# A change to a kernel

A Trainium2 kernel in raw Bass. Each change is traced through the code before it is run; then its result is given, and at the end why.

## The inputs

From the reference program:

~~~python
kernel_name = 'mk_adaln_d2_jaxref_r8_1b7aad'
~~~

The reference program's inputs, by name, type and shape:

~~~text
L0_attn_x: float32 [2, 1024, 128]
L0_attn_Wq: float32 [128, 128]
L0_attn_Wk: float32 [128, 128]
L0_attn_Wv: float32 [128, 128]
L0_ffn_cn_w1: float32 [128, 128]
L0_ffn_cn_b1: float32 [128]
L0_ffn_cn_w2: float32 [128, 64]
L0_ffn_cn_b2: float32 [64]
L0_ffn_cn_w3: float32 [64, 32]
L0_ffn_cn_b3: float32 [32]
L0_ffn_cn_w4: float32 [32, 1]
L0_ffn_cn_b4: float32 [1]
L0_ffn_gc_w1: float32 [128, 64]
L0_ffn_gc_b1: float32 [64]
L0_ffn_gc_w2: float32 [64, 32]
L0_ffn_gc_b2: float32 [32]
L0_ffn_gc_w3: float32 [32, 1]
L0_ffn_gc_b3: float32 [1]
L0_ffn_adaptive_range: float32 [1]
L0_c: float32 [2, 128]
L0_wmod: float32 [128, 768]
L1_attn_norm_w: float32 [2, 128]
L1_attn_in_proj_w: float32 [2, 512, 128]
L1_attn_conv_w: float32 [2, 256, 4]
L1_attn_conv_b: float32 [2, 256]
L1_attn_x_proj_w: float32 [2, 40, 256]
L1_attn_dt_w: float32 [2, 256, 8]
L1_attn_dt_b: float32 [2, 256]
L1_attn_A_log: float32 [2, 256, 16]
L1_attn_Dp: float32 [2, 256]
L1_attn_out_w: float32 [2, 128, 256]
L1_ffn_ln_gamma: float32 [128]
L1_ffn_ln_beta: float32 [128]
L1_ffn_router_w: float32 [128, 8]
L1_ffn_gate_up_w: float32 [8, 128, 1024]
L1_ffn_down_w: float32 [8, 512, 128]
L1_ffn_shared_gate_up_w: float32 [128, 256]
L1_ffn_shared_down_w: float32 [128, 128]
L1_c: float32 [2, 128]
L1_wmod: float32 [128, 768]
~~~

## The kernel

This version passes the check below. Parts that the changes do not touch are left out, as marked.

~~~python
from contextlib import ExitStack
from itertools import count
import numpy as np
import concourse.bass as bass
from concourse import mybir
F32 = mybir.dt.float32
BF16 = mybir.dt.bfloat16
U32 = mybir.dt.uint32
ALU = mybir.AluOpType
ACT = mybir.ActivationFunctionType
AX_X = mybir.AxisListType.X
P = 128
NB = 2
S = 1024
D = 128
TOK = NB * S
NT = TOK // P
TB = S // P
CH = 512
NC = TOK // CH
H, HD = 16, 8
BH = NB * H
DI, DS, DTR, KW = 256, 16, 8, 4
NBLK = DI // P
NL = 2
E, FF = 8, 512
FB = FF // P
EPS = 1e-5
BETA = 0.6
SHAPES = {}
_keys = count()
class Track:
    def __init__(self, ctx, nc, engine, name):
        self.engine = engine
        self.sem = ctx.enter_context(nc.semaphore(f"done_{name}"))
        self.n = 0
        self.key = next(_keys)
        self.seen = {}
    def __call__(self, instruction):
        instruction.then_inc(self.sem, 1)
        self.n += 1
        return (self.sem, self.n, self.key)
    def need(self, *marks):
        for mark in marks:
            if mark is None:
                continue
            sem, n, key = mark
            if self.seen.get(key, 0) < n:
                self.engine.wait_ge(sem, n)
                self.seen[key] = n
    def last(self):
        return (self.sem, self.n, self.key) if self.n else None
class Arrival:
    def __init__(self, ctx, nc, name):
        self.sem = ctx.enter_context(nc.semaphore(name))
        self.n = 0
        self.key = next(_keys)
    def __call__(self, instruction):
        instruction.then_inc(self.sem, 16)
        self.n += 16
    def mark(self):
        return (self.sem, self.n, self.key)
class Event:
    def __init__(self, ctx, nc, name, engine, before=0, credit=32):
        self.sem = ctx.enter_context(nc.semaphore(name))
        self.credit = credit
        engine.sem_inc(self.sem, credit - before)
    def __call__(self, instruction, by=1):
        instruction.then_inc(self.sem, by)
        return instruction
    def wait(self, engine, count):
        engine.wait_ge(self.sem, count + self.credit)
class Banks:
    def __init__(self, tensors):
        self.tensors = tensors
        self.free = [()] * len(tensors)
        self.at = 0
    def take(self, writer):
        k = self.at % len(self.tensors)
        self.at += 1
        writer.need(*self.free[k])
        return k, self.tensors[k]
    def release(self, k, *marks):
        self.free[k] = marks
def build(nc, A, out):
    ctx = ExitStack()
    with ctx:
        V = Track(ctx, nc, nc.vector, "vector")
        S_ = Track(ctx, nc, nc.scalar, "scalar")
        G = Track(ctx, nc, nc.gpsimd, "gpsimd")
        T = Track(ctx, nc, nc.tensor, "tensor")
        Q = Track(ctx, nc, nc.sync, "sync")
        K = Kernel(nc, ctx, A, out, V, S_, G, T, Q)
# ... lines 94 to 100 left out
class Kernel:
    def __init__(self, nc, ctx, A, out, V, S_, G, T, Q):
        self.nc, self.ctx, self.A, self.out = nc, ctx, A, out
        self.V, self.S, self.G, self.T, self.Q = V, S_, G, T, Q
        self.tracks = (V, S_, G, T)
        self.serial = 0
    def sb(self, scope, name, shape, dt=F32):
        return scope.enter_context(self.nc.sbuf_tensor(name, shape, dt))
    def banks(self, scope, name, n, dt=F32):
        return Banks([scope.enter_context(self.nc.psum_tensor(f"{name}{k}", [P, CH], dt)) for k in range(n)])
    def settle(self):
        for t in self.tracks + (self.Q,):
            t.need(*[o.last() for o in self.tracks])
# ... lines 114 to 118 left out
        self.N = sb("normed", [P, NT, D])
# ... lines 120 to 122 left out
        self.stat = sb("bn_parts", [P, NT, 6])
        self.mv = sb("mean_var", [P, NT, 2])
        self.ve = sb("var_eps", [P, NT])
        self.rs = sb("rstd", [P, NT])
# ... lines 127 to 131 left out
        self.mrow = [sb(f"mod_row{l}", [P, NB, 6, D]) for l in range(2)]
# ... lines 133 to 146 left out
    def modulation(self):
        nc, V, S_, T = self.nc, self.V, self.S, self.T
        with ExitStack() as scope:
# ... lines 150 to 187 left out
            self.settle()
    def gate(self, g, n):
        nc, V = self.nc, self.V
        sign, size = self.gtmp[:, 0:n], self.gtmp[:, D:D + n]
        V.need(V.last())
        V(nc.vector.tensor_scalar(sign, g, 0.0, 2.0, ALU.is_ge, ALU.mult))
        m = V(nc.vector.tensor_scalar(size, g, -1.0, None, ALU.mult))
        V.need(m)
        m = V(nc.vector.tensor_tensor(size, size, g, ALU.max))
        V.need(m)
        m = V(nc.vector.tensor_scalar(size, size, 0.25, None, ALU.max))
        V.need(m)
        return V(nc.vector.scalar_tensor_tensor(out=g, in0=sign, scalar=-1.0, in1=size, op0=ALU.add, op1=ALU.mult))
    def rstd(self, src, scale, *marks):
        nc, G = self.nc, self.G
        G.need(self.m_half, *marks)
        a = G(nc.gpsimd.tensor_scalar(self.ve[:], src, scale, EPS, ALU.mult, ALU.add))
        G.need(a)
        return G(nc.gpsimd.tensor_tensor(self.rs[:], self.ve[:], self.half[:], ALU.pow))
    def layer_norm(self, src, *marks):
        nc, V = self.nc, self.V
        V.need(*marks)
        for t in range(NT):
            m = V(nc.vector.bn_stats(self.stat[:, t, :], src[:, t, :]))
        V.need(m)
        for t in range(NT):
            m = V(nc.vector.bn_aggr(self.mv[:, t, :], self.stat[:, t, :]))
        r = self.rstd(self.mv[:, :, 1], 1.0, m)
        V.need(m, r)
        return [V(nc.vector.tensor_scalar(self.N[:, t, :], src[:, t, :], self.mv[:, t, 0:1],
                                          self.rs[:, t:t + 1], ALU.subtract, ALU.mult)) for t in range(NT)]
    def turn(self, ring, marks, scale, bias, extra=(), to=None):
        nc, S_, T, V = self.nc, self.S, self.T, self.V
        done = []
# ... lines 222 to 242 left out
    def attention(self):
        nc, A, V, S_, G, T, Q = self.nc, self.A, self.V, self.S, self.G, self.T, self.Q
        with ExitStack() as scope:
            sb = lambda n, s, d=F32: self.sb(scope, n, s, d)
            parts = nc.dram_tensor("qk_parts", (2, 3, BH, HD, S), BF16, kind="Internal").ap()
# ... lines 248 to 255 left out
            NS = 4
# ... lines 257 to 267 left out
            KR, KM = 96, 99
# ... lines 269 to 333 left out
            sc1 = scope.enter_context(nc.psum_tensor("score_q", [P, 2, CH], F32))
            sc2 = scope.enter_context(nc.psum_tensor("score_k", [P, 2, 2, CH], F32))
            avp = scope.enter_context(nc.psum_tensor("av_ps", [P, 2, CH], F32))
# ... lines 337 to 347 left out
            ND = 12
            ORDER = ("EBEBBQBEBEBOBQTBEBEBDBQBEBEBBQB", "EBEBBQBEBEBBQTBEBEBBQBEBEBOBQDB")
            SC = float(HD) ** -0.5
            class Ring:
                PAIR = 2 * (2 * TB + 1)
                base, p = -33, 0
                def step(self):
                    g, bank = self.base + self.p, (self.p + self.odd) % 2
                    self.p += 1
                    ring_read.wait(nc.tensor, g - 1)
                    return g, bank
                def enter(self, base, odd):
                    self.base, self.p, self.odd = base, 0, odd
                def here(self):
                    return self.base + self.p
            ring = Ring()
            def load(h, s):
                s2_mm.wait(nc.sync, 8 * (h - 3))
                for i in range(3):
                    loaded[s](nc.sync.dma_start(kp[s][24 * i:24 * i + 24, :],
                                                parts[1][:, bass.ds(h, 1)].rearrange("p a d t -> (p a) d t")), 16)
                    for j in range(3):
                        loaded[s](nc.sync.dma_start(qp[s][24 * i + 8 * j:24 * i + 8 * j + 8, :],
                                                    parts[0][i, bass.ds(h, 1)].rearrange("a d t -> (a d) t")), 16)
            def max_score(h, s, turn, j):
                if j == 0:
                    loaded[s].wait(nc.tensor, 16 * ND * (turn + 1))
                    split.wait(nc.vector, 5 * (h - 1))
                qt, kh = j // 2, j % 2
                g, bank = ring.step()
                ring_mm(nc.tensor.matmul(sc1[:, bank, :], qp[s][0:KR, qt * P:(qt + 1) * P],
                                         kp[s][0:KR, kh * CH:(kh + 1) * CH], start=True, stop=True))
                ring_mm.wait(nc.vector, g + 1)
                ring_read(nc.vector.tensor_reduce(mx[s % 2][:, qt, kh:kh + 1], sc1[:, bank, :], AX_X, ALU.max))
            def max_part(h, s, k, start):
                z, o = mx[s % 2], ms[s % 2]
                if k:
                    split.wait(nc.vector, 5 * h + k)
                else:
                    ring_read.wait(nc.vector, start)
                    ring_mm.wait(nc.vector, start)
                split((lambda: nc.vector.tensor_reduce(nm[:], z[:], AX_X, ALU.max, negate=True),
                       lambda: nc.vector.tensor_copy(o[:, 0, :], nm[:]),
                       lambda: nc.vector.tensor_tensor(nr[:], nm[:], o[:, 0, :], ALU.subtract),
                       lambda: nc.vector.tensor_copy(o[:, 1, :], nr[:]),
                       lambda: nc.vector.tensor_tensor(o[:, 2, :], nr[:], o[:, 1, :], ALU.subtract))[k]())
            def max_turn(h, s, turn):
# ... lines 395 to 399 left out
                ring_mm.wait(nc.vector, g + 1)
                max_in[(s - 2) % NS].wait(nc.vector, 48 * ((turn if s >= 2 else turn - 1) + 1))
                ring_read(nc.vector.tensor_copy(mt[s % 2][:], mtp[0:3 * TB, :]))
                ring_read.wait(nc.sync, g + 1)
# ... lines 404 to 407 left out
            def put_v(h, s):
                av_mm.wait(nc.gpsimd, 4 * (h - 1))
                v_put(nc.gpsimd.tensor_copy(va[s % 2][:, :, 16 * (s % 2):16 * (s % 2) + HD],
                                            vt[:, bass.ds(h, 1), :, :].rearrange("p a k d -> p (a k) d")))
# ... lines 412 to 425 left out
            def av_quad(h, s, u, pair):
                if u == 0:
                    v_put.wait(nc.tensor, h + 1)
                if s % 2 == 0 and u % 2 == 0:
                    divided.wait(nc.tensor, 2 * pair - 1 + u // 2)
                exped.wait(nc.tensor, 8 * h + 2 * u + 2)
                for j in range(4):
                    mm = nc.tensor.matmul(avp[32 * j:32 * j + 32, u // 2, :], va[s % 2][:, 4 * (u % 2) + j, :],
                                          pt[u % 2][:, j, :], start=(s % 2 == 0 and u % 2 == 0),
                                          stop=(s % 2 == 1 and u % 2 == 1))
                av_mm(mm)
            def av_evac(h, qh, pair):
                av_mm.wait(nc.scalar, 4 * h + 2 * qh + 2)
                out_mm.wait(nc.scalar, 2 * pair - 1 + qh)
                av_out(nc.scalar.activation(ot[qh][:], avp[:, qh, :], ACT.Copy))
            def out_rows(qh):
                return avp[:, qh, 0:P].rearrange("p (k c) -> p k c", c=32)
            def out_turn(pair, qh):
                av_out.wait(nc.tensor, 2 * pair + 1 + qh)
                for k in range(4):
                    mm = nc.tensor.matmul(out_rows(qh)[:, k, :], ot[qh][:, k * P:(k + 1) * P], sel[:],
                                          start=True, stop=True)
                out_mm(mm)
            def divide(pair, qh):
                res = out_rows(qh).rearrange("p k (a c) -> p k a c", a=2)
                divided.wait(nc.vector, 2 * pair - 1 + qh)
                out_mm.wait(nc.vector, 2 * pair + 1 + qh)
                recips(nc.vector.reciprocal(rc[qh][:], res[:, :, :, HD]))
                recips.wait(nc.vector, 2 * pair + 1 + qh)
                divided(nc.vector.tensor_tensor(
                    ox[:, bass.ds(2 * pair + 2, 2), 4 * qh:4 * qh + 4, :].rearrange("p a k d -> p k a d"),
                    res[:, :, :, 0:HD], rc[qh][:][:, :, :, None].to_broadcast([P, 4, 2, HD]), ALU.mult))
# ... lines 458 to 503 left out
            LOOPS = BH // NS - 1
# ... lines 505 to 531 left out
    def coupling(self):
        nc, A, V, S_, G, T, Q = self.nc, self.A, self.V, self.S, self.G, self.T, self.Q
        with ExitStack() as scope:
# ... lines 535 to 560 left out
            U = self.HT
# ... lines 562 to 575 left out
            for i, dst in ((1, g1), (2, g2), (3, g3)):
                k, ps = ring.take(T)
                n = dst.shape[0]
                w = wlast["gc"][:] if i == 3 else wt["gc", i][:]
                mm = T(nc.tensor.matmul(ps[0:n, 0:NB], w, src[:], start=True, stop=True))
                S_.need(mm)
                if i < 3:
                    m = S_(nc.scalar.activation(dst[:], ps[0:n, 0:NB], ACT.Gelu, bias=bs["gc", i][:],
                                                scale=1.0 / S if i == 1 else 1.0))
                else:
                    m = S_(nc.scalar.activation(dst[:], ps[0:n, 0:NB], ACT.Tanh, bias=blast["gc"][:], scale=0.5))
                ring.release(k, m)
                T.need(m)
                src = dst
            V.need(m)
            m = V(nc.vector.tensor_scalar(beta[:], g3[:], rng[:], 0.7, ALU.mult, ALU.mult))
            V.need(m)
            m = V(nc.vector.tensor_scalar(beta[:], beta[:], 0.1, None, ALU.add))
            V.need(m)
            ready = [(ht[c],) for c in range(NC)]
            turned = [None] * NC
            stages = ((1, D, h1), (2, D // 2, h2), (3, D // 4, h3), (4, P, cp))
            for cycle in range(3):
                marks = [None] * NC
                for i, n, dst in stages:
                    for c in range(NC):
                        cs = slice(c * CH, (c + 1) * CH)
                        src = U[:, cs] if i == 1 else stages[i - 2][2][c][:]
                        w = wlast["cn"] if i == 4 else wt["cn", i]
                        k, ps = ring.take(T)
                        T.need(*(ready[c] if i == 1 else (marks[c],)))
                        mm = T(nc.tensor.matmul(ps[0:n, :], w[:], src, start=True, stop=True))
                        S_.need(mm)
                        if i < 4:
                            marks[c] = S_(nc.scalar.activation(dst[c][:], ps[0:n, :], ACT.Gelu, bias=bs["cn", i][:]))
                        else:
                            marks[c] = S_(nc.scalar.activation(dst[c][:], ps[0:n, :], ACT.Tanh,
                                                               bias=blast["cn"][:], scale=0.5))
                        ring.release(k, marks[c])
                for c in range(NC):
                    cs = slice(c * CH, (c + 1) * CH)
                    b = c // 2
                    k, ps = ring.take(T)
                    mm = T(nc.tensor.matmul(ps[:], twist[:], U[:, cs], start=True, stop=True))
                    V.need(marks[c])
                    m = V(nc.vector.tensor_scalar(cp[c][:], cp[c][:], alpha[:], beta[:, b:b + 1], ALU.mult, ALU.add))
                    V.need(m, mm)
                    m = V(nc.vector.tensor_tensor(cp[c][:], ps[:], cp[c][:], ALU.mult))
                    ring.release(k, m)
                    V.need(m)
                    m = V(nc.vector.tensor_tensor(U[:, cs], U[:, cs], cp[c][:], ALU.add))
                    ready[c] = (m,)
                    S_.need(m)
            for c in range(NC):
                cs = slice(c * CH, (c + 1) * CH)
                b = c // 2
                S_.need(*ready[c])
                m = S_(nc.scalar.activation(h1[c][:], U[:, cs], ACT.Copy, scale=self.mcol[0][:, 5, b:b + 1]))
                T.need(m)
                k, ps = ring.take(T)
                for j in range(4):
                    mm = nc.tensor.transpose(ps[:, j * P:(j + 1) * P], h1[c][:, j * P:(j + 1) * P], self.ident[:])
                mm = T(mm)
                V.need(mm)
                xc = self.X[:, 4 * c:4 * c + 4, :].rearrange("p k d -> p (k d)")
                m = V(nc.vector.tensor_tensor(xc, xc, ps[:], ALU.add))
                ring.release(k, m)
            self.settle()
    def mod_rows(self, dst, src, l, shift, marks):
        nc, V, G = self.nc, self.V, self.G
        done = []
        for b, (eng, e) in enumerate(((V, nc.vector), (G, nc.gpsimd))):
            ts = slice(b * TB, (b + 1) * TB)
            eng.need(self.m_row, *marks[ts])
            row = lambda i: self.mrow[l][:, b, i:i + 1, :].to_broadcast([P, TB, D])
            m = eng(e.tensor_tensor(dst[:, ts, :], src[:, ts, :], row(shift + 1), ALU.mult))
            eng.need(m)
            done += [eng(e.tensor_tensor(dst[:, ts, :], dst[:, ts, :], row(shift), ALU.add))] * TB
        return done
    def mamba(self):
        nc, A, V, S_, G, T, Q = self.nc, self.A, self.V, self.S, self.G, self.T, self.Q
        with ExitStack() as scope:
            sb = lambda n, s, d=F32: self.sb(scope, n, s, d)
            R2 = 2 * DS
            in_w = Arrival(scope, nc, "in_mamba")
            def load(name, shape, src, dt=F32):
                t = sb(name, shape, dt)
                in_w(nc.sync.dma_start(t[:], src))
                return t
            nw = load("norm_w", [P, NL], A["norm_w"])
            cb = load("conv_b", [P, NL, NBLK], A["conv_b"])
            dp = load("d_skip", [P, NL, NBLK], A["Dp"])
            am = load("a_log", [P, NL, NBLK, DS], A["A_log"])
            ow = load("out_w", [P, NBLK, NL, D], A["out_wT"])
            rowsel = load("row_ident", [3 * R2, R2], A["k_rows"])
            iw = sb("in_w", [P, NL, 2 * DI])
            csb = [sb(f"c_row{s}", [P, S]) for s in range(2)]
            cw = [csb[0][:].rearrange("p (j e) -> p j e", j=KW), sb("tap_w", [P, KW, DI])[:]]
            xw = sb("x_proj_w", [P, NBLK, NL, 3 * R2 + DTR])
            LOW = slice(3 * R2, 3 * R2 + DTR)
            dtw = sb("dt_w", [3 * R2 + DTR + 1, NL, DI])
            in_w(nc.scalar.dma_start(dtw[LOW], A["dt_wT"]))
            in_w(nc.scalar.dma_start(dtw[3 * R2 + DTR:], A["dt_b"]))
            for l in range(NL):
                in_w(nc.sync.dma_start(iw[:, l, :], A["in_wT"][l]))
                in_w(nc.scalar.dma_start(cw[l], A["conv_wT"][l:l + 1].to_broadcast([P, KW, DI])))
                in_w(nc.sync.dma_start(xw[:, :, l, LOW], A["xp_wT"][:, :, l, 0:DTR]))
                for r in range(3):
                    in_w(nc.sync.dma_start(xw[:, :, l, r * R2:(r + 1) * R2], A["xp_wT"][:, :, l, DTR:DTR + R2]))
            sel = sb("row_select", [3 * R2, R2, P], BF16)
            xm = sb("x_mamba", [P, NT, D])
            flat = sb("momentum", [P, NBLK * 2 * S])
            hp = flat[:, 0:NB * (S + KW - 1)].rearrange("p (b t) -> p b t", b=NB)
            xb = sb("x_inner", [P, NBLK, NB, S])
            zs = sb("silu_z", [P, NBLK, NB, S])
            delta = sb("delta", [P, NBLK, NB, S])
            du = sb("delta_x", [P, NBLK, NB, S])
            dr = sb("delta_low", [3 * R2 + DTR + 1, TOK])
            bcr = csb[1][0:3 * R2, 0:CH]
            bcm = sb("bc_mid", [3 * R2, CH], BF16)
            bc = sb("bc_parts", [3 * R2, TOK], BF16)
            ddiag = sb("d_diag", [P, NBLK, P])
            beta = sb("momentum_beta", [P, S])
            bsb = [sb(f"b_row{s}", [P, S]) for s in range(2)]
            da = [sb(f"decay{s}", [P, NBLK, S]) for s in range(2)]
            mi = [flat[:, s * NBLK * S:(s + 1) * NBLK * S].rearrange("p (k t) -> p k t", k=NBLK) for s in range(2)]
            hh = self.HT[:].rearrange("p (k t) -> p k t", k=NBLK)
            yp = [self.N[:].rearrange("p a d -> p (a d)").rearrange("p (k t) -> p k t", k=NBLK)]
            normed = self.layer_norm(self.X)
            xm_ready = self.mod_rows(xm, self.N, 1, 0, normed)
            m_beta = V(nc.vector.memset(beta[:], BETA))
            m_ones = V(nc.vector.memset(dr[3 * R2:, :], 1.0))
            V.need(in_w.mark())
            for l in range(NL):
                m_taps = V(nc.vector.tensor_tensor(cw[l], cw[l],
                                                   iw[:, l:l + 1, 0:DI].to_broadcast([P, KW, DI]), ALU.mult))
            S_.need(in_w.mark())
            S_(nc.scalar.activation(sel[:], rowsel[:][:, :, None].to_broadcast([3 * R2, R2, P]), ACT.Copy))
            m_a = S_(nc.scalar.activation(am[:].rearrange("p l k n -> p (l k n)"),
                                          am[:].rearrange("p l k n -> p (l k n)"), ACT.Exp))
            V.need(m_a)
            m_a = V(nc.vector.tensor_scalar(am[:].rearrange("p l k n -> p (l k n)"),
                                            am[:].rearrange("p l k n -> p (l k n)"), -1.0, None, ALU.mult))
            v = locals()
            for l in range(NL):
                with ExitStack() as pre:
                    ring = self.banks(pre, f"m{l}_ps", 4)
                    wide = Banks([pre.enter_context(nc.psum_tensor(f"m{l}_wide{k}", [P, S], F32)) for k in range(2)])
                    if l:
                        xm_ready = self.mamba_out(l - 1, ring, v)
                    self.mamba_inputs(l, ring, wide, v, xm_ready)
                    self.settle()
                self.mamba_scan(l, v)
            with ExitStack() as post:
                xm_ready = self.mamba_out(NL - 1, self.banks(post, "m_out", 4), v)
                for b, (eng, e) in enumerate(((V, nc.vector), (G, nc.gpsimd))):
                    ts = slice(b * TB, (b + 1) * TB)
                    eng.need(*xm_ready)
                    row = self.mrow[1][:, b, 2:3, :].to_broadcast([P, TB, D])
                    m = eng(e.tensor_tensor(xm[:, ts, :], xm[:, ts, :], row, ALU.mult))
                    eng.need(m)
                    eng(e.tensor_tensor(self.X[:, ts, :], self.X[:, ts, :], xm[:, ts, :], ALU.add))
                self.settle()
    def mamba_inputs(self, l, ring, wide, v, xm_ready):
        nc, V, S_, G, T = self.nc, self.V, self.S, self.G, self.T
        xm, hp, xb, zs, delta, du, dr, bc = (v[n] for n in ("xm", "hp", "xb", "zs", "delta", "du", "dr", "bc"))
        iw, xw, cw, cb, dtw, nw, LOW = (v[n] for n in ("iw", "xw", "cw", "cb", "dtw", "nw", "LOW"))
        R2 = 2 * DS
        N, ssq = self.N, self.stat[:, :, 0]
        for c in range(NC):
            ts = slice(4 * c, 4 * c + 4)
            S_.need(xm_ready[4 * c])
            a = S_(nc.scalar.activation(N[:, ts, :], xm[:, ts, :], ACT.Square))
            V.need(a)
            a = V(nc.vector.tensor_reduce(ssq[:, ts], N[:, ts, :], AX_X, ALU.add))
        r = self.rstd(ssq, 1.0 / D, a)
        V.need(r, *xm_ready)
        pads = V(nc.vector.memset(hp[:, :, 0:KW - 1], 0.0))
        normed = [V(nc.vector.tensor_scalar(N[:, t, :], xm[:, t, :], self.rs[:, t:t + 1], None, ALU.mult))
                  for t in range(NT)]
        chunk = [(c // 2, (c % 2) * CH) for c in range(NC)]
        V.need(v["in_w"].mark())
        ht = self.turn(ring, normed, lambda b: nw[:, l:l + 1], None, (v["in_w"].mark(),),
                       to=lambda c: hp[:, chunk[c][0], KW - 1 + chunk[c][1]:KW - 1 + chunk[c][1] + CH])
        T.need(v["in_w"].mark(), v["m_taps"], v["m_ones"], pads)
        conv, low, ws = {}, {}, {}
        def inner(c):
            b, off = chunk[c]
            T.need(ht[c])
            for blk in range(NBLK):
                k, ps = ring.take(T)
                for j in range(KW):
                    mm = nc.tensor.matmul(ps[:], cw[l][:, j, blk * P:(blk + 1) * P], hp[:, b, off + j:off + j + CH],
                                          start=(j == 0), stop=(j == KW - 1))
                S_.need(T(mm))
                conv[blk, c] = S_(nc.scalar.activation(xb[:, blk, b, off:off + CH], ps[:], ACT.Silu,
                                                       bias=cb[:, l, blk:blk + 1]))
                ring.release(k, conv[blk, c])
        def gate(c):
            b, off = chunk[c]
            for blk in range(NBLK):
                k, ps = ring.take(T)
                mm = T(nc.tensor.matmul(ps[:], iw[:, l, DI + blk * P:DI + (blk + 1) * P],
                                        hp[:, b, KW - 1 + off:KW - 1 + off + CH], start=True, stop=True))
                S_.need(mm)
                ring.release(k, S_(nc.scalar.activation(zs[:, blk, b, off:off + CH], ps[:], ACT.Silu)))
        def project(c):
            b, off = chunk[c]
            cs = slice(c * CH, (c + 1) * CH)
            T.need(*[conv[blk, c] for blk in range(NBLK)])
            k, ps = ring.take(T)
            for blk in range(NBLK):
                mm = nc.tensor.matmul(ps[0:3 * R2 + DTR, :], xw[:, blk, l, :], xb[:, blk, b, off:off + CH],
                                      start=(blk == 0), stop=(blk == NBLK - 1))
            mm = T(mm)
            S_.need(mm)
            S_(nc.scalar.activation(dr[LOW, cs], ps[LOW, :], ACT.Copy))
            low[c] = S_.last()
            a = S_(nc.scalar.activation(bc[:, cs], ps[0:3 * R2, :], ACT.Copy))
            V.need(a)
            rest, mid = v["bcr"], v["bcm"]
            a = V(nc.vector.tensor_tensor(rest[:], ps[0:3 * R2, :], bc[:, cs], ALU.subtract))
            ring.release(k, a)
            V.need(a)
            a = V(nc.vector.tensor_copy(mid[:], rest[:]))
            V.need(a)
            V(nc.vector.tensor_copy(bc[R2:2 * R2, cs], mid[R2:2 * R2, :]))
            a = V(nc.vector.tensor_tensor(bc[2 * R2:, cs], rest[2 * R2:, :], mid[2 * R2:, :], ALU.subtract))
            V.need(a)
        def softplus(b):
            T.need(low[2 * b], low[2 * b + 1])
            for blk in range(NBLK):
                k, ps = wide.take(T)
                for c in range(2):
                    mm = nc.tensor.matmul(ps[:, c * CH:(c + 1) * CH], dtw[3 * R2:, l, blk * P:(blk + 1) * P],
                                          dr[3 * R2:, b * S + c * CH:b * S + (c + 1) * CH], start=True, stop=True)
                mm = T(mm)
                out, w = delta[:, blk, b, :], du[:, blk, b, :]
                S_.need(mm)
                a = S_(nc.scalar.activation(out, ps[:], ACT.Abs))
                S_.need(a)
                x_ = S_(nc.scalar.activation(out, out, ACT.Exp, scale=-1.0))
                V.need(x_)
                a = V(nc.vector.tensor_scalar(w, out, 1.0, None, ALU.add))
                V.need(a)
                a = V(nc.vector.scalar_tensor_tensor(out=out, in0=w, scalar=-1.0, in1=out,
                                                     op0=ALU.add, op1=ALU.subtract))
                V.need(a)
                a = V(nc.vector.scalar_tensor_tensor(out=out, in0=ps[:], scalar=0.0, in1=out,
                                                     op0=ALU.max, op1=ALU.subtract))
                wide.release(k, a)
                ws[blk, b] = a
        def delta_end(b):
            for blk in range(NBLK):
                out, w = delta[:, blk, b, :], du[:, blk, b, :]
                S_.need(ws[blk, b])
                ln = S_(nc.scalar.activation(w, w, ACT.Ln))
                V.need(ln, ws[blk, b])
                a = V(nc.vector.tensor_tensor(out, out, w, ALU.add))
                G.need(a, conv[blk, 2 * b], conv[blk, 2 * b + 1])
                G(nc.gpsimd.tensor_tensor(w, out, xb[:, blk, b, :], ALU.mult))
        inner(0)
        inner(1)
        project(0)
        inner(2)
        project(1)
        inner(3)
        softplus(0)
        project(2)
        gate(0)
        gate(1)
        project(3)
        delta_end(0)
        gate(2)
        softplus(1)
        delta_end(1)
        gate(3)
        for blk in range(NBLK):
            G(nc.gpsimd.tensor_scalar(v["ddiag"][:, blk, :], self.ident[:], v["dp"][:, l, blk:blk + 1], None, ALU.mult))
    def mamba_out(self, l, ring, v):
        nc, V, T = self.nc, self.V, self.T
        xm, zs, ow = (v[n] for n in ("xm", "zs", "ow"))
        done = []
        for c in range(NC):
            k, ps = ring.take(T)
            for j in range(4):
                t = 4 * c + j
                b, off = t // TB, (t % TB) * P
                for blk in range(NBLK):
                    mm = nc.tensor.matmul(ps[:, j * P:(j + 1) * P], zs[:, blk, b, off:off + P],
                                          ow[:, blk, l, :], start=(blk == 0), stop=(blk == NBLK - 1))
            mm = T(mm)
            V.need(mm)
            x4 = xm[:, 4 * c:4 * c + 4, :].rearrange("p k d -> p (k d)")
            m = V(nc.vector.tensor_tensor(x4, x4, ps[:], ALU.add))
            ring.release(k, m)
            done += [m] * 4
        return done
    def mamba_scan(self, l, v):
        nc, V, S_, G, T = self.nc, self.V, self.S, self.G, self.T
        with ExitStack() as scope:
            yps = scope.enter_context(nc.psum_tensor(f"y{l}", [P, NBLK, S], F32))
            bps = scope.enter_context(nc.psum_tensor(f"b{l}", [P, S], F32))
            cps = scope.enter_context(nc.psum_tensor(f"c{l}", [P, S], F32))
            ev = lambda n, e: Event(scope, nc, f"{n}{l}", e)
            b_mm, c_mm = ev("b_mm", nc.tensor), ev("c_mm", nc.tensor)
            b_out, c_out = ev("b_out", nc.scalar), ev("c_out", nc.scalar)
# ... lines 883 to 885 left out
            GC = 384
            ysum, gated = ev("y_sum", nc.tensor), ev("gated", nc.vector)
            xb, zs, delta, du, bc, sel = (v[n] for n in ("xb", "zs", "delta", "du", "bc", "sel"))
            am, bsb, csb, da, mi, hh, yp = (v[n] for n in ("am", "bsb", "csb", "da", "mi", "hh", "yp"))
            beta = v["beta"]
            def skip(b):
                gated.wait(nc.tensor, 2 * b)
                for blk in range(NBLK):
                    for c in range(2):
                        nc.tensor.matmul(yps[:, blk, c * CH:(c + 1) * CH], v["ddiag"][:, blk, :],
                                         xb[:, blk, b, c * CH:(c + 1) * CH], start=True, stop=False,
                                         skip_group_check=True)
            def gate(b):
                ysum.wait(nc.vector, DS * (b + 1))
                count = V if b == NB - 1 else gated
                for blk in range(NBLK):
                    count(nc.vector.tensor_tensor(zs[:, blk, b, :], zs[:, blk, b, :], yps[:, blk, :], ALU.mult))
            def rows(b, n):
                g = b * DS + n
                for ps, r, done, left in ((bps, n, b_mm, b_out), (cps, n + DS, c_mm, c_out)):
                    left.wait(nc.tensor, g)
                    for c in range(2):
                        mm = nc.tensor.matmul(ps[:, c * CH:(c + 1) * CH],
                                              sel[:, bass.ds(r, 1), :].rearrange("k a p -> k (a p)"),
                                              bc[:, b * S + c * CH:b * S + (c + 1) * CH], start=True, stop=True)
                    done(mm)
            def copies(b, n, s):
                g = b * DS + n
                b_mm.wait(nc.scalar, g + 1)
                mom.wait(nc.scalar, 2 * (g - 1))
                b_out(nc.scalar.activation(bsb[s][:], bps[:], ACT.Copy))
                c_mm.wait(nc.scalar, g + 1)
                ys.wait(nc.scalar, 2 * (g - 1))
# ... lines 919 to 924 left out
            def products(b, n, s):
                g = b * DS + n
                b_out.wait(nc.gpsimd, g + 1)
                hs.wait(nc.gpsimd, 2 * (g - 1))
                for blk in range(NBLK):
                    mom(nc.gpsimd.tensor_tensor(mi[s][:, blk, :], du[:, blk, b, :], bsb[s][:], ALU.mult))
# ... lines 931 to 948 left out
            def y_rest(b, n, s):
                g = b * DS + n
                c_out.wait(nc.gpsimd, g + 1)
                ysum.wait(nc.gpsimd, g)
                hs.wait(nc.gpsimd, 2 * g + 2)
                yg(nc.gpsimd.tensor_tensor(yp[0][:, 1, GC:], hh[:, 1, GC:], csb[s][:, GC:], ALU.mult))
            def sums(b, n, last=False):
                g = b * DS + n
                for blk in range(NBLK):
                    ys.wait(nc.tensor, 2 * g + blk + 1)
                    if blk:
                        yg.wait(nc.tensor, g + 1)
                    for c in range(2):
                        mm = nc.tensor.matmul(yps[:, blk, c * CH:(c + 1) * CH], self.ident[:],
                                              yp[0][:, blk, c * CH:(c + 1) * CH], start=False, stop=last,
                                              skip_group_check=True)
                ysum(mm)
# ... lines 966 to 994 left out
    def experts(self):
        nc, A, V, S_, G, T, Q = self.nc, self.A, self.V, self.S, self.G, self.T, self.Q
        with ExitStack() as scope:
# ... lines 998 to 1025 left out
            def fetch(e, s):
                dn_mm.wait(nc.sync, NC * (e - 1))
                got[s](nc.sync.dma_start(gu[s][:], A["gate_up_w"][bass.ds(e, 1)].rearrange("a d f -> (a d) f")), 16)
                got[s](nc.sync.dma_start(dn[s][:], A["down_w"][bass.ds(e, 1)].rearrange("a p k d -> (a p) k d")), 16)
# ... lines 1030 to 1099 left out
            gups = scope.enter_context(nc.psum_tensor("gate_up_ps", [P, 3, 2, CH], F32))
            dps = scope.enter_context(nc.psum_tensor("down_ps", [P, 2, CH], F32))
            Q.need(m_zero)
            def step_up(u, i, s, c, f, kf, behind):
# ... lines 1104 to 1112 left out
                gu_mm.wait(nc.vector, st + 1)
                gate.wait(nc.vector, st - 1)
                clip(nc.vector.tensor_scalar(gc[k2][:], gups[:, kf, 0, :], -10.0, 10.0, ALU.max, ALU.min))
                clip.wait(nc.scalar, st + 1)
                hid.wait(nc.scalar, st - 1)
                gate(nc.scalar.activation(sg[k2][:], gc[k2][:], ACT.Silu))
            def step_hid(u, c, f, kf):
                st = FB * u + f
                gate.wait(nc.vector, st + 1)
                dn_mm.wait(nc.vector, u - 1)
                hid(nc.vector.tensor_tensor(act[c % 2][:, f, :], sg[f % 2][:], gups[:, kf, 1, :], ALU.mult))
            def down(u, s, c):
                hid.wait(nc.tensor, FB * (u + 1))
                summed.wait(nc.tensor, 4 * (u - 1))
                for j in range(4):
                    for f in range(FB):
                        mm = nc.tensor.matmul(dps[:, c % 2, j * P:(j + 1) * P], act[c % 2][:, f, j * P:(j + 1) * P],
                                              dn[s][:, f, :], start=(f == 0), stop=(f == FB - 1))
                dn_mm(mm)
            def add_up(u, e1, c):
                dn_mm.wait(nc.vector, u + 1)
                for j in range(4):
                    t = 4 * c + j
                    summed.wait(nc.vector, 4 * u)
                    summed(nc.vector.scalar_tensor_tensor(
                        out=acc[:, t, :], in0=dps[:, c % 2, j * P:(j + 1) * P],
                        scalar=comb[:, bass.ds(e1, 1), t], in1=acc[:, t, :], op0=ALU.mult, op1=ALU.add))
# ... lines 1140 to 1164 left out
            add_up(u, E, NC - 1)
            summed.wait(nc.vector, 4 * NC * E)
            summed.wait(nc.gpsimd, 4 * NC * E)
            for b, (eng, e) in enumerate(((V, nc.vector), (G, nc.gpsimd))):
                ts = slice(b * TB, (b + 1) * TB)
# ... lines 1170 to 1174 left out
    def store(self):
        nc, Q = self.nc, self.Q
        with ExitStack() as scope:
            stored = Arrival(scope, nc, "stored")
            for b in range(NB):
                stored(nc.sync.dma_start(self.out[b].rearrange("(k p) d -> p k d", p=P),
                                         self.X[:, b * TB:(b + 1) * TB, :]))
            nc.sync.wait_ge(stored.sem, stored.n)
_NAMES = ["WqT", "WkT", "WvT", "cn_w1", "cn_w2", "cn_w3", "cn_w4", "cn_b1", "cn_b2", "cn_b3", "cn_b4",
          "gc_w1", "gc_w2", "gc_w3", "gc_b1", "gc_b2", "gc_b3"]
def _layout(inputs):
# ... lines 1186 to 1217 left out
    a["k_groupsum"] = np.tile(np.eye(32, dtype=np.float32), (4, 1))
    twist = np.zeros((P, P), np.float32)
    for to, frm, sign in ((0, 2, 1.0), (1, 3, -1.0), (2, 0, -1.0), (3, 1, 1.0)):
        twist[32 * frm + np.arange(32), 32 * to + np.arange(32)] = sign
    a["k_twist"] = twist
    a["k_rows"] = np.tile(np.eye(2 * DS, dtype=np.float32), (3, 1))
    a["k_iota"] = np.tile(np.arange(E, dtype=np.float32), (P, 1))
    return {k: np.ascontiguousarray(v) for k, v in a.items()}
def kernel(**inputs):
    import concourse.bacc as bacc
    from concourse.bass_utils import run_bass_kernel_spmd
    nc = bacc.Bacc("TRN2", target_bir_lowering=False, num_devices=1)
    arrays = _layout(inputs)
    args = {n: nc.dram_tensor(f"in_{n}", a.shape, mybir.dt.from_np(a.dtype), kind="ExternalInput").ap()
            for n, a in arrays.items()}
    out = nc.dram_tensor("out", (NB, S, D), F32, kind="ExternalOutput").ap()
    build(nc, args, out)
    r = run_bass_kernel_spmd(nc, [{f"in_{n}": a for n, a in arrays.items()}], core_ids=[0])
    return r.results[0]["out"]
~~~

## The check

Each version is built for the chip and then run in the instruction-level simulator with its race detector on. The run must end, and the outputs must be finite and agree with the reference within bounds. A version can fail by a data race, a semaphore race, a deadlock, NaN or inf, wrong values, a read of memory that it has not written, or a refusal by the build. The simulator fills memory that was never written with NaN and refuses most reads of bytes that still belong to an earlier tile. The race detector takes semaphore waits and drains, with what follows from them, as order. Queue order serves between TensorE's matmuls and transposes, except in the row-tile case below; on another engine it does not order a compute instruction's write after an earlier compute instruction's read, whatever the distance. It also counts as data races, when nothing orders them, two engines on one PSUM bank and 32-partition quadrant, reads included; two matmuls from different row tiles of one tiling mode into one bank and quadrant; and two Pool instructions in which different Q7 cores both read or both write the same 16 partitions, the cores being counted from each operand's start partition. A wait on an engine's compute instruction covers its earlier compute instructions. Most reads of SBUF or PSUM bytes last written under another tensor's name are refused, padding included.

## Change 1, to the kernel above

~~~diff
--- before.py
+++ after.py
@@ -644,13 +644,14 @@
     def mod_rows(self, dst, src, l, shift, marks):
         nc, V, G = self.nc, self.V, self.G
         done = []
-        for b, (eng, e) in enumerate(((V, nc.vector), (G, nc.gpsimd))):
-            ts = slice(b * TB, (b + 1) * TB)
+        cuts = (0, TB, 3 * TB // 2, NT)
+        for eng, e, at, to in zip((V, V, G), (nc.vector, nc.vector, nc.gpsimd), cuts, cuts[1:]):
+            ts, b, n = slice(at, to), at // TB, to - at
             eng.need(self.m_row, *marks[ts])
-            row = lambda i: self.mrow[l][:, b, i:i + 1, :].to_broadcast([P, TB, D])
+            row = lambda i: self.mrow[l][:, b, i:i + 1, :].to_broadcast([P, n, D])
             m = eng(e.tensor_tensor(dst[:, ts, :], src[:, ts, :], row(shift + 1), ALU.mult))
             eng.need(m)
-            done += [eng(e.tensor_tensor(dst[:, ts, :], dst[:, ts, :], row(shift), ALU.add))] * TB
+            done += [eng(e.tensor_tensor(dst[:, ts, :], dst[:, ts, :], row(shift), ALU.add))] * n
         return done
     def mamba(self):
         nc, A, V, S_, G, T, Q = self.nc, self.A, self.V, self.S, self.G, self.T, self.Q
@@ -701,21 +702,23 @@
             mi = [flat[:, s * NBLK * S:(s + 1) * NBLK * S].rearrange("p (k t) -> p k t", k=NBLK) for s in range(2)]
             hh = self.HT[:].rearrange("p (k t) -> p k t", k=NBLK)
             yp = [self.N[:].rearrange("p a d -> p (a d)").rearrange("p (k t) -> p k t", k=NBLK)]
+            G(nc.gpsimd.memset(beta[:], BETA))
+            m_ones = G(nc.gpsimd.memset(dr[3 * R2:, :], 1.0))
+            G.need(m_ones)
+            S_.need(in_w.mark())
+            m_a = S_(nc.scalar.activation(am[:].rearrange("p l k n -> p (l k n)"),
+                                          am[:].rearrange("p l k n -> p (l k n)"), ACT.Exp))
             normed = self.layer_norm(self.X)
             xm_ready = self.mod_rows(xm, self.N, 1, 0, normed)
-            m_beta = V(nc.vector.memset(beta[:], BETA))
-            m_ones = V(nc.vector.memset(dr[3 * R2:, :], 1.0))
-            V.need(in_w.mark())
+            first_rms = self.rms_stats(xm, xm_ready)
+            V.need(in_w.mark(), m_a)
             for l in range(NL):
                 m_taps = V(nc.vector.tensor_tensor(cw[l], cw[l],
                                                    iw[:, l:l + 1, 0:DI].to_broadcast([P, KW, DI]), ALU.mult))
-            S_.need(in_w.mark())
-            S_(nc.scalar.activation(sel[:], rowsel[:][:, :, None].to_broadcast([3 * R2, R2, P]), ACT.Copy))
-            m_a = S_(nc.scalar.activation(am[:].rearrange("p l k n -> p (l k n)"),
-                                          am[:].rearrange("p l k n -> p (l k n)"), ACT.Exp))
-            V.need(m_a)
-            m_a = V(nc.vector.tensor_scalar(am[:].rearrange("p l k n -> p (l k n)"),
-                                            am[:].rearrange("p l k n -> p (l k n)"), -1.0, None, ALU.mult))
+            V(nc.vector.tensor_scalar(am[:].rearrange("p l k n -> p (l k n)"),
+                                      am[:].rearrange("p l k n -> p (l k n)"), -1.0, None, ALU.mult))
+            G.need(in_w.mark())
+            G(nc.gpsimd.tensor_copy(sel[:], rowsel[:][:, :, None].to_broadcast([3 * R2, R2, P])))
             v = locals()
             for l in range(NL):
                 with ExitStack() as pre:
@@ -723,7 +726,8 @@
                     wide = Banks([pre.enter_context(nc.psum_tensor(f"m{l}_wide{k}", [P, S], F32)) for k in range(2)])
                     if l:
                         xm_ready = self.mamba_out(l - 1, ring, v)
-                    self.mamba_inputs(l, ring, wide, v, xm_ready)
+                    rms = self.rms_stats(xm, xm_ready) if l else first_rms
+                    self.mamba_inputs(l, ring, wide, v, xm_ready, rms)
                     self.settle()
                 self.mamba_scan(l, v)
             with ExitStack() as post:
@@ -736,20 +740,23 @@
                     eng.need(m)
                     eng(e.tensor_tensor(self.X[:, ts, :], self.X[:, ts, :], xm[:, ts, :], ALU.add))
                 self.settle()
-    def mamba_inputs(self, l, ring, wide, v, xm_ready):
+    def rms_stats(self, xm, ready):
+        nc, V, S_ = self.nc, self.V, self.S
+        N, ssq = self.N, self.stat[:, :, 0]
+        for c in range(NC):
+            ts = slice(4 * c, 4 * c + 4)
+            S_.need(ready[4 * c], ready[4 * c + 3])
+            a = S_(nc.scalar.activation(N[:, ts, :], xm[:, ts, :], ACT.Square))
+            V.need(a)
+            a = V(nc.vector.tensor_reduce(ssq[:, ts], N[:, ts, :], AX_X, ALU.add))
+        return self.rstd(ssq, 1.0 / D, a)
+    def mamba_inputs(self, l, ring, wide, v, xm_ready, rms):
         nc, V, S_, G, T = self.nc, self.V, self.S, self.G, self.T
         xm, hp, xb, zs, delta, du, dr, bc = (v[n] for n in ("xm", "hp", "xb", "zs", "delta", "du", "dr", "bc"))
         iw, xw, cw, cb, dtw, nw, LOW = (v[n] for n in ("iw", "xw", "cw", "cb", "dtw", "nw", "LOW"))
         R2 = 2 * DS
-        N, ssq = self.N, self.stat[:, :, 0]
-        for c in range(NC):
-            ts = slice(4 * c, 4 * c + 4)
-            S_.need(xm_ready[4 * c])
-            a = S_(nc.scalar.activation(N[:, ts, :], xm[:, ts, :], ACT.Square))
-            V.need(a)
-            a = V(nc.vector.tensor_reduce(ssq[:, ts], N[:, ts, :], AX_X, ALU.add))
-        r = self.rstd(ssq, 1.0 / D, a)
-        V.need(r, *xm_ready)
+        N = self.N
+        V.need(rms, *xm_ready)
         pads = V(nc.vector.memset(hp[:, :, 0:KW - 1], 0.0))
         normed = [V(nc.vector.tensor_scalar(N[:, t, :], xm[:, t, :], self.rs[:, t:t + 1], None, ALU.mult))
                   for t in range(NT)]
@@ -759,18 +766,17 @@
                        to=lambda c: hp[:, chunk[c][0], KW - 1 + chunk[c][1]:KW - 1 + chunk[c][1] + CH])
         T.need(v["in_w"].mark(), v["m_taps"], v["m_ones"], pads)
         conv, low, ws = {}, {}, {}
-        def inner(c):
+        def inner(c, blk):
             b, off = chunk[c]
             T.need(ht[c])
-            for blk in range(NBLK):
-                k, ps = ring.take(T)
-                for j in range(KW):
-                    mm = nc.tensor.matmul(ps[:], cw[l][:, j, blk * P:(blk + 1) * P], hp[:, b, off + j:off + j + CH],
-                                          start=(j == 0), stop=(j == KW - 1))
-                S_.need(T(mm))
-                conv[blk, c] = S_(nc.scalar.activation(xb[:, blk, b, off:off + CH], ps[:], ACT.Silu,
-                                                       bias=cb[:, l, blk:blk + 1]))
-                ring.release(k, conv[blk, c])
+            k, ps = ring.take(T)
+            for j in range(KW):
+                mm = nc.tensor.matmul(ps[:], cw[l][:, j, blk * P:(blk + 1) * P], hp[:, b, off + j:off + j + CH],
+                                      start=(j == 0), stop=(j == KW - 1))
+            S_.need(T(mm))
+            conv[blk, c] = S_(nc.scalar.activation(xb[:, blk, b, off:off + CH], ps[:], ACT.Silu,
+                                                   bias=cb[:, l, blk:blk + 1]))
+            ring.release(k, conv[blk, c])
         def gate(c):
             b, off = chunk[c]
             for blk in range(NBLK):
@@ -832,24 +838,23 @@
                 ln = S_(nc.scalar.activation(w, w, ACT.Ln))
                 V.need(ln, ws[blk, b])
                 a = V(nc.vector.tensor_tensor(out, out, w, ALU.add))
-                G.need(a, conv[blk, 2 * b], conv[blk, 2 * b + 1])
-                G(nc.gpsimd.tensor_tensor(w, out, xb[:, blk, b, :], ALU.mult))
-        inner(0)
-        inner(1)
-        project(0)
-        inner(2)
-        project(1)
-        inner(3)
-        softplus(0)
-        project(2)
+                eng, e = (G, nc.gpsimd) if b == 0 else (V, nc.vector)
+                eng.need(a, conv[blk, 2 * b], conv[blk, 2 * b + 1])
+                eng(e.tensor_tensor(w, out, xb[:, blk, b, :], ALU.mult))
+        for c in range(NC):
+            inner(c, 0)
+            if c:
+                project(c - 1)
+            inner(c, 1)
+            if c == 3:
+                softplus(0)
+        project(3)
         gate(0)
-        gate(1)
-        project(3)
+        softplus(1)
+        for c in range(1, NC):
+            gate(c)
         delta_end(0)
-        gate(2)
-        softplus(1)
         delta_end(1)
-        gate(3)
         for blk in range(NBLK):
             G(nc.gpsimd.tensor_scalar(v["ddiag"][:, blk, :], self.ident[:], v["dp"][:, l, blk:blk + 1], None, ALU.mult))
     def mamba_out(self, l, ring, v):
~~~

### Trace

1. Hunks in order.
- H1 `mod_rows`: three cuts (0,8), (8,12), (12,16) on V, V, G; touches `dst`, `src`, `mrow`, the `done` list.
- H2 `mamba` head: memsets of `beta` and `dr[96:]` move from V to G, followed by `G.need(m_ones)`; the Exp of `am` moves ahead of `layer_norm`.
- H2, rest: `first_rms` is issued before the taps; the `sel` copy moves from ScalarE to G; the name `m_beta` goes.
- H3 layer loop: `rms_stats` is called before `mamba_inputs` when l = 1.
- H4 new `rms_stats`: `N`, `stat`, `ve`, `rs`; its ScalarE wait gains `ready[4c+3]`.
- H5 `inner(c, blk)`: one block per call; `ring` banks, `xb`.
- H6 `delta_end(1)` product moves to V; the calls are reordered; `ring`, `wide`, `du`, `delta`, `dr`, `zs`.

2. H1 counts. TB = 8 and NT = 16, so cuts = (0, 8, 12, 16). b = 0, 1, 1 and n = 8, 4, 4, giving 16 marks. Each `row` lambda is called inside its own trip. Does G read `N[12:16]` early? `eng.need(self.m_row, *marks[ts])` waits on marks 12..15. Each add follows `eng.need(m)`. V and G write disjoint tiles of `xm`. The other callers of `mod_rows` are left out; the list they receive keeps its length and per-tile meaning.

3. H2 memsets on G. `beta` is fresh and takes 128 partitions. `dr` has 3·32+8+1 = 105 partitions, so `dr[96:]` is 9 partitions starting at 96, in SBUF, which is legal for Pool.
- Do the two Pool writes break the Q7 rule? Counted from the start partition, `beta` partitions 96..111 belong to core 6, and `dr` partitions 96..104 to core 0.
- No wait stands between the two memsets. `G.need(m_ones)` comes only after the second.
- The check names "two Pool instructions in which different Q7 cores both read or both write the same 16 partitions". Both instructions write within partitions 96..111, and from different cores.
- The addresses differ, since these are two tensors, but the rule as worded names partitions and not bytes. The PSUM clause beside it likewise names a bank and quadrant and not bytes.
- The Trainium skill, "GPSIMD Engine Reference", states that consecutive Pool instructions form no barrier: a core starts the next instruction when its own share of the previous one is done. Core 0 can therefore write the `dr` rows while core 6 still writes `beta` in the same 16 partitions.
- `G.need(m_ones)` fences the offset memset from later Pool work. Nothing fences it from the `beta` memset in front of it.

4. Other neighbours of the offset memset. Earlier Pool work is behind the `self.settle()` that ends `coupling`, in which G waits on its own last mark; the call order in `build` is left out. The next Pool instruction is in `rstd`, after `G.need(m_ones)`. Only the `beta` memset stays unordered with it. Every other printed Pool operand starts at partition 0, including `sel` and `rowsel` (96 partitions), so their cores coincide.

5. `dr` readers and writers. Is ScalarE's `dr[LOW, cs]` write ordered after the memset? `T.need(..., v["m_ones"], pads)` precedes the matmuls, and `S_.need(mm)` in `project` follows them. Row 104 is read by the `softplus` matmul after the same wait. This one closes.

6. Removed `m_beta`. Of `beta`, `mamba_scan` prints `beta = v["beta"]` only, and some of its lines are left out, so a use of `v["m_beta"]` cannot be excluded or assumed. `beta` is read in the scan, after `self.settle()`, which covers `G.last()`. `v["m_ones"]` and `v["m_taps"]` still exist.

7. `am`. The Exp follows `S_.need(in_w.mark())`, and all loads are issued above that line, so the mark is the full count. The negation on V follows `V.need(in_w.mark(), m_a)`. Readers are in the scan, behind `settle`. Is there a cycle? The DMAs on the scalar queue are issued before the wait and depend on nothing later.

8. `sel` copy on G. It is an fp32 to bf16 cast in SBUF with no PSUM operand. `rowsel` is covered by `G.need(in_w.mark())`. The TensorE readers in `rows` come after `settle`. The moved `S_.need(in_w.mark())` still precedes the `cb` bias reads. G's read of `dp` is now covered directly.

9. `rms_stats`, l = 0. The Square overwrites `N[ts]`, which `mod_rows` read.
- c=0 and c=1 wait on V's first add.
- c=2 (tiles 8..11) waits on V's second add.
- c=3 waits on G's add, and each add follows its own multiply.
- `ssq` overwrites `stat` after `bn_aggr`; `V.need(m, r)` in `layer_norm` covered that read.
- `rstd` rewrites `ve` and `rs` after `G.need(..., a)`, where `a` is a V mark later than the readers of `rs`.
- V rewrites `N` after `V.need(rms, ...)`, which follows from the last reduce.
For l = 1 the order matches the old position, with marks from `mamba_out`.

10. H5 and H6, `ring` of 4 banks. Each `take` waits on that bank's release marks, and every user releases before the next call.
- The order is inner(0,0), inner(0,1), inner(1,0), project(0), inner(1,1), and so on. `project(c-1)` needs `conv[0,c-1]` and `conv[1,c-1]`, both issued in trip c-1.
- `softplus(0)` at c=3 needs `low[0]` and `low[1]`, set at c=1 and c=2.
- `softplus(1)` follows `project(3)`, with `low[2]` set at c=3.
- For c = 1 and 3, `inner(c)` reads `hp` columns of chunk c-1; `T.need(ht[c-1])` came earlier.
- `bcr` and `bcm` reuse is closed by the final `V.need(a)` in `project`.
- All waits point to instructions issued earlier, so there is no cycle.

11. `wide`, 2 tensors. `softplus(1)` takes tensors 0 and 1 again after V's last read, recorded by `wide.release(k, a)`. ScalarE's Abs precedes that read through `x_`. PSUM use stays 4 + 4 banks for l = 0.

12. `delta_end`. Ln on `w` follows `ws`. For b = 1, V's product writes `w` after `eng.need(a, conv...)`, a wait on its own add that read `w`. G's b = 0 products touch other slices of `du` and `delta`. `zs` writes for l = 1 follow `mm`, which follows the `mamba_out` matmuls on TensorE. The arithmetic is unchanged.

13. Weighing. Steps 2, 4, 5 and 7 to 12 close on quoted waits. Step 6 rests partly on lines left out, with no printed sign of a fault. Step 3 stays open: two back-to-back Pool writes into partitions 96..111 from cores 6 and 0, unordered on every schedule. If the detector applies the rule to partitions, as worded, the run stops there with a data race. If it also demands overlapping bytes, the version passes. The forecast follows the wording: a data race at the second memset.

Verdict before the run: it fails with a data race (chance of passing: 42 in 100).

### Result

The version failed with a data race.

~~~text
RaceCondition: Serialization hazard (Pool instruction with Q7 core 6 writing SBUF partitions 96-111 then Pool instruction with Q7 core 0 writing SBUF partitions 96-111): the earlier instruction is Pool instruction #59 and engine Pool is only synchronized with Pool instructions through #58 when the current instruction issues; two Q7 cores both reading, or both writing, the same 16 SBUF partitions at the same time can corrupt data and hang the Pool engine (seen on trn2 hardware). Make the Pool engine wait for the earlier instruction's completion before it issues the current one.
Earlier instruction:
I-3492 :  PL Memset wait:S[done_tensor]>=97 out=[dt.float32@momentum_beta_set:[[1024, 128], [1, 1024]]] mode=Const constant=1058642330  update:S[done_gpsimd]++1
Current instruction:
I-3493 :  PL Memset out=[dt.float32@delta_low_set+196608:[[2048, 9], [1, 2048]]] mode=Const constant=1065353216  update:S[done_gpsimd]++1
~~~

## Trying a fix

Step 3 found this: instruction I-3492 is the `beta` memset, core 6 on partitions 96-111, and I-3493 the `dr[3 * R2:, :]` memset, core 0 there. Pool is synchronized only through #58, and #59 is the `beta` memset. A repair can wait on that memset's mark between them.

~~~diff
--- before.py
+++ after.py
@@ -703,5 +703,5 @@
             hh = self.HT[:].rearrange("p (k t) -> p k t", k=NBLK)
             yp = [self.N[:].rearrange("p a d -> p (a d)").rearrange("p (k t) -> p k t", k=NBLK)]
-            G(nc.gpsimd.memset(beta[:], BETA))
+            G.need(G(nc.gpsimd.memset(beta[:], BETA)))
             m_ones = G(nc.gpsimd.memset(dr[3 * R2:, :], 1.0))
             G.need(m_ones)
~~~

The inner call returns the mark of the `beta` memset, so Pool waits for all its cores before the `dr` memset issues, and `G.need(m_ones)` already fences the work after it. The wait counts an earlier instruction of the same queue, so it adds no cycle and no memory. The rest of change 1 has not run yet and could hide a second fault, but the waits in `rms_stats`, the reordered `ring` and `delta_end` close when recounted, which favours a pass. Chance of passing: 89 in 100.

The patched version passed the check.

The run confirms that the added wait removes the hazard and that no second fault stood behind it in this check; the patched version was not run on a chip. The patch cures the fault. It gives up only the overlap of the two memsets on the Pool cores, and both stay on GpSimd as change 1 set out. The printed lines show no other offset Pool operand to mend.

## Why change 1 failed

The deciding rule comes from the check: different Q7 cores, counted from each operand's start partition, may not both read or both write one group of 16 partitions unordered, even in different tensors. Here both write. In the original kernel both memsets ran on VectorE, outside this rule. The message reports corruption and hangs seen on trn2 hardware; this pair was not run on a chip.

The trace in hindsight. Step 3 decided it, and it holds. The result settles step 13's doubt: the detector applies the rule to partitions, without overlapping bytes.

Steps 2, 4 and 6 rested partly on left-out lines. The message's "through #58" bears out step 4 on earlier Pool work. The patched version keeps the three-cut `mod_rows` and also lacks `m_beta`, and its pass closes steps 2 and 6 for the check.

To carry over. When a compute instruction runs on GpSimd, count its Q7 cores from each operand's start partition, and compare them with those of the Pool instructions before and after it. Where different cores both read or both write the same 16 partitions, a completion wait or an explicit drain must order the two instructions, even where the tensors differ. Where the cores coincide on every shared group, this rule asks for no wait.
